# A change to a kernel

A Trainium2 kernel in raw Bass. Each change is traced through the code before it is run; then its result is given, and at the end why.

## The inputs

From the reference program:

~~~python
kernel_name = 'mk_macaron_d1_jaxref_r4_401141'
_drawn_inputs = setup_inputs
def setup_inputs(seed: int=0):
    np.random.seed(seed)
    _w = jnp.asarray
    def _L0_attn_setup():
        import jax, jax.numpy as jnp
        import numpy as np
        B, L, D, H = (2, 512, 256, 16)
        d = D // H
        key = jax.random.key(seed)
        ks = jax.random.split(key, 6)
        X = jax.random.normal(ks[0], (B, L, D), dtype=jnp.float32)
        scale = 0.02
        Wq = scale * jax.random.normal(ks[1], (D, D), dtype=jnp.float32)
        Wk = scale * jax.random.normal(ks[2], (D, D), dtype=jnp.float32)
        Wv = scale * jax.random.normal(ks[3], (D, D), dtype=jnp.float32)
        Wc = scale * jax.random.normal(ks[4], (D, D), dtype=jnp.float32)
        Ltri = scale * jax.random.normal(ks[5], (H, d, d), dtype=jnp.float32)
        return {'X': X, 'Wq': Wq, 'Wk': Wk, 'Wv': Wv, 'Wc': Wc, 'Ltri': Ltri}
    _L0_attn_in = _L0_attn_setup()
    def _L0_ffn_setup():
        import math
        import jax, jax.numpy as jnp
        import numpy as np
        TOP_K = 2
        CAP_FACTOR = 1.25
        CLAMP = 10000.0
        key = jax.random.key(seed)
        k1, k2, k3, k4, k5 = jax.random.split(key, 5)
        B, S, D, F, E = (4, 512, 256, 1024, 8)
        std = 0.02
        return {'x': jax.random.normal(k1, (B, S, D), dtype=jnp.float32), 'Wr': jax.random.normal(k2, (D, E), dtype=jnp.float32) * std, 'W1': jax.random.normal(k3, (E, D, F), dtype=jnp.float32) * std, 'W3': jax.random.normal(k4, (E, D, F), dtype=jnp.float32) * std, 'W2': jax.random.normal(k5, (E, F, D), dtype=jnp.float32) * std}
    _L0_ffn_in = _L0_ffn_setup()
    _d = {'L0_attn_X': _L0_attn_in['X'], 'L0_attn_Wq': _L0_attn_in['Wq'], 'L0_attn_Wk': _L0_attn_in['Wk'], 'L0_attn_Wv': _L0_attn_in['Wv'], 'L0_attn_Wc': _L0_attn_in['Wc'], 'L0_attn_Ltri': _L0_attn_in['Ltri'], 'L0_ffn_Wr': _L0_ffn_in['Wr'], 'L0_ffn_W1': _L0_ffn_in['W1'], 'L0_ffn_W3': _L0_ffn_in['W3'], 'L0_ffn_W2': _L0_ffn_in['W2']}
    _x0 = _d['L0_attn_X']
    _d['L0_attn_X'] = jax.random.normal(jax.random.fold_in(jax.random.key(seed), 1), (4, 2048, 256), dtype=_x0.dtype)
    del _x0
    return _d
def setup_inputs(seed=0):
    import zlib
    import numpy as np
    out = dict(_drawn_inputs(seed))
    spreads = {}
    factors = {'L0_attn_Wq': 3.036,
     'L0_attn_Wk': 2.973,
     'L0_attn_Wv': 3.026,
     'L0_attn_Wc': 2.998,
     'L0_attn_Ltri': 4.086,
     'L0_ffn_Wr': 12.063,
     'L0_ffn_W1': 3.937,
     'L0_ffn_W3': 3.898,
     'L0_ffn_W2': 3.884}
    for name, (base, spread) in spreads.items():
        noise = np.random.default_rng([zlib.crc32(name.encode()), seed]).standard_normal(out[name].shape)
        drawn = base * np.exp(spread * noise) if base else spread * noise
        out[name] = jnp.asarray(drawn.astype(out[name].dtype))
    for name, factor in factors.items():
        out[name] = (out[name] * factor).astype(out[name].dtype)
    return out
~~~

## The kernel

This version passes the check below. Parts that the changes do not touch are left out, as marked.

~~~python
from contextlib import ExitStack
import concourse.bass as bass
from concourse import mybir
F32 = mybir.dt.float32
F32R = mybir.dt.float32r
BF16 = mybir.dt.bfloat16
I32 = mybir.dt.int32
U32 = mybir.dt.uint32
ALU = mybir.AluOpType
ACT = mybir.ActivationFunctionType
AX_X = mybir.AxisListType.X
P = 128
T = 4 * 2048
D = 256
KD = D // P
E = 8
TOPK = 2
F = 1024
KF = F // P
CAP = -(-T * TOPK * 5 // (4 * E))
H = 16
HD = D // H
HH = P // HD
NC = 4
GT = NC * P
G = T // GT
GB = 2048 // GT
TS = 256
TPE = CAP // TS
# ... lines 30 to 34 left out
PIECE = WCOLS // PIECES
NR = 8
GR = T // (NR * P)
ROWS = T + TS
# ... lines 39 to 44 left out
def wait(eng, sem, value):
    if isinstance(value, int) and value <= 0:
        return
    eng.wait_ge(sem, value)
def wait_alone(eng, sem, value, passed):
    eng.wait_ge(sem, value)
    eng.sem_inc(passed, 1)
def mm3(pe, out, a, b, first, last):
    pe.matmul(out, a[0], b[0], start=first, stop=False)
    pe.matmul(out, a[0], b[1], start=False, stop=False)
    return pe.matmul(out, a[1], b[0], start=False, stop=last)
class Memory:
    def __init__(self, nc, ctx, prefix):
        self.nc, self.ctx, self.prefix = nc, ctx, prefix
    def sb(self, name, shape, dt=F32):
        return self.ctx.enter_context(self.nc.sbuf_tensor(self.prefix + name, shape, dt))
    def ps(self, name):
        return self.ctx.enter_context(self.nc.psum_tensor(self.prefix + name, [P, 512], F32))
    def sem(self, name):
        return self.ctx.enter_context(self.nc.semaphore(self.prefix + name))
def inverse_root(dve, y, seed, v):
# ... lines 66 to 69 left out
    for _ in range(3):
        s = seed.bitcast(F32)
        dve.tensor_tensor(s, y, y, ALU.mult)
        dve.drain()
        dve.scalar_tensor_tensor(s, s, -0.5, v, ALU.mult, ALU.mult)
        dve.drain()
        dve.scalar_tensor_tensor(y, s, 1.5, y, ALU.add, ALU.mult)
        dve.drain()
class Norm:
    def __init__(self, m, name, n):
        self.n = n
        self.stats = m.sb(name + "_stats", [P, n, 6])
        self.mv = m.sb(name + "_mv", [P, n, 2])
# ... lines 83 to 89 stand in the diff
        for c in range(self.n):
            dve.bn_aggr(self.mv[:, c, :], self.stats[:, c, :])
        dve.drain()
# ... lines 93 to 108 stand in the diff
        self.idx = m.sb("r_idx", [P, n, TOPK])
        self.oh = m.sb("r_oh", [P, n, TOPK, E])
        self.chosen = m.sb("r_chosen", [P, n, E], BF16)
        self.diff = m.sb("r_diff", [P, n])
        self.exp = m.sb("r_exp", [P, n])
        self.den = m.sb("r_den", [P, n])
        self.prob = m.sb("r_prob", [P, n, TOPK])
        self.pos = m.sb("r_pos", [P, n, E])
        self.ohpos = m.sb("r_ohpos", [P, n, TOPK, E])
        self.slotf = m.sb("r_slotf", [P, n, TOPK])
        self.slot = m.sb("r_slot", [P, n, TOPK], I32)
        self.row = m.sb("r_row", [P, n, TOPK], I32)
# ... lines 121 to 123 left out
        self.at = m.sb("r_at", [P, n, TOPK])
        self.entry = [m.sb(f"r_entry{b}", [P, n, TOPK, 2]) for b in range(bufs)]
        self.entry_at = [m.sb(f"r_entry_at{b}", [P, n, TOPK], I32) for b in range(bufs)]
        self.bufs = bufs
        self.more = m.sb("r_more", [P, E])
        self.seen = m.sb("r_seen", [P, E], BF16)
        self.xn_ready = m.sem("r_xn_ready")
        self.turned = m.sem("r_turned")
        self.xnT_ready = m.sem("r_xnT_ready")
        self.lg_made = m.sem("r_lg_made")
        self.diff_ready = m.sem("r_diff_ready")
        self.exp_ready = m.sem("r_exp_ready")
        self.chosen_ready = m.sem("r_chosen_ready")
        self.rank_made = m.sem("r_rank_made")
        self.rank_read = m.sem("r_rank_read")
        self.entry_ready = m.sem("r_entry_ready")
        self.entered = [m.sem(f"r_entered{b}") for b in range(bufs)]
        self.seen_ready = m.sem("r_seen_ready")
        self.count_made = m.sem("r_count_made")
# ... lines 143 to 146 left out
    def transposes(self, pe, g, xn):
        pe.wait_ge(self.xn_ready, g + 1)
        for b in range(self.n // 2):
            if b >= len(self.turn_banks):
                pe.wait_ge(self.xnT_ready, self.n // 2 * g + b + 1 - len(self.turn_banks))
            bank = self.turn_banks[b % len(self.turn_banks)]
            for c in range(2):
                for h in range(KD):
                    at = (h * 2 + c) * P
                    ins = pe.transpose(bank[:, at:at + P], xn[:, 2 * b + c, h * P:(h + 1) * P], self.k.ident[:])
            ins.then_inc(self.turned, 1)
# ... lines 158 to 163 left out
    def logits(self, pe, g):
        pe.wait_ge(self.xnT_ready, self.n // 2 * (g + 1))
        for c in range(self.n):
            at = self.LG_AT + c * E
            for h in range(KD):
                ins = pe.matmul(self.lg_bank[:, at:at + E], self.xnT[:, h, c * P:(c + 1) * P], self.k.wr[:, h, :],
                                start=(h == 0), stop=(h == KD - 1))
        ins.then_inc(self.lg_made, 1)
    def choose(self, dve, g):
        n = self.n
        dve.wait_ge(self.lg_made, g + 1)
        dve.tensor_scalar(self.lg[:], self.lg_bank[:, self.LG_AT:self.LG_AT + n * E].rearrange("p (c e) -> p c e", c=n),
                          -CLAMP, CLAMP, ALU.max, ALU.min)
        dve.drain()
        for c in range(n):
            dve.max(self.top[:, c, :], self.lg[:, c, :])
        dve.drain()
        dve.tensor_tensor(self.diff[:], self.top[:, :, 1], self.top[:, :, 0], ALU.subtract).then_inc(self.diff_ready, 1)
        for c in range(n):
            dve.max_index(self.topi[:, c, :], self.top[:, c, :], self.lg[:, c, :])
        dve.drain()
        dve.tensor_copy(self.idx[:], self.topi[:, :, 0:TOPK])
        dve.drain()
        dve.tensor_tensor(self.oh[:], self.k.expert[:].unsqueeze(1).unsqueeze(1).broadcast_to([P, n, TOPK, E]),
                          self.idx[:].unsqueeze(3).broadcast_to([P, n, TOPK, E]), ALU.is_equal)
        dve.drain()
        dve.tensor_tensor(self.chosen[:], self.oh[:, :, 0, :], self.oh[:, :, 1, :],
                          ALU.add).then_inc(self.chosen_ready, 1)
# ... lines 192 to 196 left out
    def ranks(self, pe, g):
        n, out = self.n, self.rank_out()
        pe.wait_ge(self.chosen_ready, g + 1)
# ... lines 200 to 206 left out
    def place(self, dve, g, b, entered):
        n, entry, entry_at = self.n, self.entry[b], self.entry_at[b]
        dve.wait_ge(self.rank_made, g + 1)
        dve.tensor_tensor(self.pos[:], self.rank_out(),
                          self.k.region[:].unsqueeze(1).broadcast_to([P, n, E]), ALU.add).then_inc(self.rank_read, 1)
        dve.tensor_reduce(self.more[:], self.chosen[:].rearrange("p c e -> p e c"), AX_X, ALU.add)
        dve.drain()
        dve.tensor_tensor(self.seen[:], self.seen[:], self.more[:], ALU.add).then_inc(self.seen_ready, 1)
# ... lines 215 to 230 left out
        wait(dve, self.entered[b], entered)
        token = self.k.token[:].rearrange("p (g c) -> p g c", c=n)
        token = token[:, g] if isinstance(g, int) else token[:, bass.ds(g, 1)].rearrange("p o c -> p (o c)")
        dve.tensor_copy(entry[:, :, :, 0].bitcast(I32), token.unsqueeze(2).broadcast_to([P, n, TOPK]))
        dve.tensor_scalar(entry[:, :, :, 1], self.prob[:], 0.5, None, ALU.mult)
        dve.drain()
        dve.tensor_tensor(entry_at[:], self.at[:], self.drop[:], ALU.add).then_inc(self.entry_ready, 1)
    def enter(self, pool, g, b):
        wait_alone(pool, self.entry_ready, g + 1, self.k.passed)
        for c in range(self.n):
            for j in range(TOPK):
                pool.indirect_dma_start(
                    self.table, bass.IndirectOffsetOnAxis(ap=self.entry_at[b][:, c, j:j + 1], axis=0),
                    self.entry[b][:, c, j, :], None,
                    bounds_check=SLOTS - 1, oob_is_err=False).then_inc(self.entered[b], 16)
# ... lines 246 to 256 stand in the diff
        dve.drain()
        dve.tensor_scalar(cnti, cnti, TS.bit_length() - 1, None, ALU.logical_shift_right)
        dve.drain()
        dve.tensor_scalar(cnt, cnti, 1.0, None, ALU.max)
        dve.drain()
        dve.tensor_copy(ntile[:], cnt)
        dve.tensor_tensor_scan(scan, cnt, zero, 0.0, ALU.add, ALU.add)
        dve.memset(first_tile[:, 0:1], 0.0)
        dve.drain()
        dve.tensor_copy(first_tile[:, 1:E + 1], scan)
class Setup:
    def __init__(self, m, k, inputs, bank_b, bank_m):
        self.k, self.inputs, self.pb, self.pm = k, inputs, bank_b, bank_m
        self.raw_qk = m.sb("su_raw_qk", [P, KD, 2 * D])
        self.raw_vk = m.sb("su_raw_vk", [P, KD, 2 * D])
        self.wc = m.sb("su_wc", [P, KD, D])
        self.lt = m.sb("su_lt", [P, KD, HD])
        self.low = m.sb("su_low", [P, P])
        self.lbd = m.sb("su_lbd", [P, KD, P])
        self.bbd = m.sb("su_bbd", [P, KD, P])
        self.wr_loaded, self.loads = m.sem("su_wr_loaded"), m.sem("su_loads")
        self.masks0, self.masks = m.sem("su_masks0"), m.sem("su_masks")
        self.split, self.tri_ready = m.sem("su_split"), m.sem("su_tri_ready")
        self.bbd_made, self.bbd_ready = m.sem("su_bbd_made"), m.sem("su_bbd_ready")
        self.fold_made = m.sem("su_fold_made")
    def load_router(self, q):
        q.dma_start(self.k.wr[:], self.inputs["wr"].rearrange("(k p) n -> p k n", p=P)).then_inc(self.wr_loaded, 16)
    def load(self, q):
        inputs, loads = self.inputs, self.loads
        def by_k(w):
            return w.rearrange("(k p) n -> p k n", p=P)
        q.dma_start(self.raw_qk[:, :, 0:D], by_k(inputs["wqT"])).then_inc(loads, 16)
        q.dma_start(self.raw_qk[:, :, D:2 * D], by_k(inputs["wkT"])).then_inc(loads, 16)
        q.dma_start(self.raw_vk[:, :, 0:D], by_k(inputs["wvT"])).then_inc(loads, 16)
        q.dma_start(self.raw_vk[:, :, D:2 * D], by_k(inputs["wkT"])).then_inc(loads, 16)
        q.dma_start(self.wc[:], by_k(inputs["wcT"])).then_inc(loads, 16)
        q.dma_start(self.lt[:], inputs["ltriT"].rearrange("(a h) k e -> (h k) a e", a=KD)).then_inc(loads, 16)
    def make_masks(self, pool):
# ... lines 295 to 304 left out
        pool.memset(k.ones[:], 1.0).then_inc(masks0, 1)
# ... lines 306 to 355 left out
    def fold_heads(self, pe):
        pe.wait_ge(self.tri_ready, KD)
        for a in range(KD):
            ins = pe.matmul(self.pb[:, a * P:(a + 1) * P], self.lbd[:, a, :], self.lbd[:, a, :], start=True, stop=True)
        ins.then_inc(self.bbd_made, 1)
        pe.wait_ge(self.bbd_ready, 1)
        for a in range(KD):
            ins = pe.matmul(self.pm[:, a * D:(a + 1) * D], self.bbd[:, a, :], self.wc[:, a, :], start=True, stop=True)
# ... lines 364 to 366 left out
def load_expert(sp, w, e, raw, raw_loaded, n):
    w1, w3, w2 = w
    pick = (lambda t: t[e]) if isinstance(e, int) else (lambda t: t[bass.ds(e, 1)].rearrange("o a b -> (o a) b"))
    for q in range(PIECES):
        wait(sp, raw_loaded[q % 2], 16 * (PIECES // 2 * n + q // 2))
        if q * PIECE < W2AT:
            kk, col = divmod(q * PIECE, 2 * F)
            src = pick(w1 if col < F else w3)[kk * P:(kk + 1) * P, col % F:col % F + PIECE]
# ... lines 375 to 391 left out
        xn = [m.sb(f"xn{s}", [P, NR, D]) for s in range(2)]
        zeros = m.sb("zeros", [P, D])
        unfilled = m.sb("unfilled", [P, SCOLS, 2])
        turn_banks = [m.ps(f"turn{i}") for i in range(4)]
# ... lines 396 to 398 left out
        x_loaded = [m.sem(f"x_loaded{s}") for s in range(2)]
# ... lines 400 to 405 left out
        x_g, x1_g, xn_g = (t[0:T, :].rearrange("(g c p) d -> g p c d", p=P, c=NR) for t in (x_in, x1_out, xn_out))
        def group(t, g):
            return t[g] if isinstance(g, int) else t[bass.ds(g, 1)].rearrange("o p c d -> p (o c) d")
# ... lines 409 to 417 left out
                def load(g, s):
                    sp.dma_start(xin[s][:], group(x_g, g)).then_inc(x_loaded[s], 16)
# ... lines 420 to 445 left out
                def step(g, s, i):
                    act.wait_ge(x_loaded[s], 16 * i + 16)
                    act.dma_start(group(x1_g, g), xin[s][:]).then_inc(x_copied[s], 16)
                    r.keep_xnT(act, g)
                    act.dma_start(group(xn_g, g), xn[s][:]).then_inc(xn_stored[s], 16)
                    r.weigh(act, g)
                    if isinstance(g, int) and g == 0:
                        su.high_parts(act)
# ... lines 454 to 466 left out
                def step(g, s, i, last=False):
                    r.choose(dve, g)
                    r.place(dve, g, s, 16 * NR * TOPK * i)
                    if not last:
                        ln(g + 2, s, i + 1)
                    if isinstance(g, int) and g == 0:
                        su.low_parts(dve)
# ... lines 474 to 502 left out
                def step(g, s, i):
                    r.transposes(pe, g, xn[s])
                    wait(pe, r.chosen_ready, g)
                    r.logits(pe, g)
                    wait(pe, r.rank_read, g)
                    r.ranks(pe, g)
# ... lines 509 to 517 left out
def expert_phase(nc, k, name, xn, acc, table, w, slot_a, raw, raw_loaded, tiles, loaded):
    ntile, first_tile = tiles
    with ExitStack() as ctx:
# ... lines 521 to 538 left out
        psy = m.ctx.enter_context(nc.psum_tensor(name + "psy", [P, 2, 512], F32))
# ... lines 540 to 543 left out
        x_loaded = m.sem("x_loaded")
# ... lines 545 to 570 left out
        with nc.Block() as block:
# ... lines 572 to 637 left out
            def _(pe):
                pe.nop().then_inc(x_turned, 1)
                pe.nop().then_inc(y_made, 1)
                def turn(n_loaded):
                    pe.wait_ge(x_loaded, n_loaded)
                    for half in range(KD):
                        for sub in range(2):
                            at = half * TS + sub * P
                            ins = pe.transpose(psx[:, at:at + P], xrow[:, sub, half * P:(half + 1) * P], k.ident[:])
                    ins.then_inc(x_turned, 1)
                def tile(e, s, t, g):
                    hi, lo = slots[s]
                    def wt(at):
                        return hi[:, at:at + P], lo[:, at:at + P]
                    def w2t(f):
                        at = W2AT + f * D
# ... lines 654 to 657 left out
                    for j in range(FJ):
                        pe.wait_ge(hid_ready, 4 * g + j + 1)
                        for fi in range(2):
                            f = 2 * j + fi
                            for ps, base in ((ps1[j % 2], 0), (ps3[j % 2], F)):
                                for kk in range(KD):
                                    ins = mm3(pe, ps[:, fi * TS:(fi + 1) * TS], wt(kk * 2 * F + base + f * P),
# ... lines 665 to 668 left out
                    for j in range(FJ):
                        pe.wait_ge(h_ready, 4 * g + j + 1)
                        for fi in range(2):
                            f = 2 * j + fi
                            for sub in range(2):
                                at = f * TS + sub * P
                                ins = mm3(pe, psy[:, sub, 0:D], (h[0][:, at:at + P], h[1][:, at:at + P]), w2t(f),
# ... lines 676 to 682 left out
            def _(act):
# ... lines 684 to 686 left out
                def high_x(n):
                    act.wait_ge(x_turned, n)
                    act.activation(xT[0][:], psx[:].rearrange("p (k t) -> p k t", k=KD), ACT.Copy).then_inc(x_high, 1)
                def tile(e, s, t, g):
                    if first_of(t):
                        act.wait_ge(y_made, g + 1)
                    for j in range(FJ):
# ... lines 694 to 697 left out
                        act.activation(h[0][:, j * 512:(j + 1) * 512], hid[:, j % 2, :], ACT.Copy).then_inc(h_high, 1)
# ... lines 699 to 707 left out
                    for sub in range(2):
                        ins = act.activation(yrow[:, sub, :], psy[:, sub, 0:D], ACT.Copy, scale=y_weight[:, sub:sub + 1])
                    ins.then_inc(y_kept, 1)
# ... lines 711 to 716 left out
            def _(dve):
                dve.nop().then_inc(hid_ready, 2)
                dve.nop().then_inc(w_low, PIECES)
                def low_w(e, s, q):
                    dve.wait_ge(w_high, PIECES * e + q + 1)
                    dve.tensor_tensor(piece(slots[1 - s][1], q), piece(raw, q), piece(slots[1 - s][0], q).bitcast(F32),
                                      ALU.subtract).then_inc(w_low, 1)
                def low_x(n):
                    dve.wait_ge(x_high, n)
                    dve.tensor_tensor(xT[1][:], psx[:].rearrange("p (k t) -> p k t", k=KD), xT[0][:].bitcast(F32),
                                      ALU.subtract).then_inc(x_ready, 1)
                def tile(e, s, t, g):
                    for j in range(FJ):
                        dve.wait_ge(gated, 4 * g + j + 1)
                        dve.tensor_tensor(hid[:, j % 2, :], ps3[j % 2][:], gate[:, j % 2, :],
                                          ALU.mult).then_inc(hid_ready, 1)
                        dve.wait_ge(h_high, 4 * g + j + 1)
                        at = slice(j * 512, (j + 1) * 512)
                        dve.tensor_tensor(h[1][:, at], hid[:, j % 2, :], h[0][:, at].bitcast(F32),
                                          ALU.subtract).then_inc(h_ready, 1)
                        if first_of(t):
                            for q in with_pair[j]:
                                low_w(e, s, q)
                    low_x(g + 2)
                    if first_of(t):
                        for q in range(before_y[0], PIECES):
                            low_w(e, s, q)
                low_x(1)
                experts(dve, tile)
def middle_phase(nc, k, x1_in, xn_out, x2_out, table, tiles_out):
    ntile, first_tile = tiles_out
# ... lines 748 to 778 stand in the diff
        sc_made = m.sem("sc_made")
        prob_ready = m.sem("prob_ready")
        kv_made = m.sem("kv_made")
        state_ready = m.sem("state_ready")
        fresh = m.sem("fresh")
        y_made = m.sem("y_made")
        y_high = m.sem("y_high")
        y_ready = m.sem("y_ready")
        o_made = m.sem("o_made")
        x2_ready = m.sem("x2_ready")
        x2_stored = m.sem("x2_stored")
        xn2_stored = m.sem("xn2_stored")
        vzero = m.sem("vzero")
# ... lines 792 to 801 stand in the diff
            step(1, False, False)
            with eng.Fori(2, G - 1) as g:
                step(g, False, False)
            step(G - 1, False, True)
        with nc.Block() as block:
# ... lines 807 to 827 stand in the diff
                sp.wait_ge(x2_stored, 16 * G)
                sp.wait_ge(xn2_stored, 16 * G)
# ... lines 830 to 850 stand in the diff
            def _(pe):
                def turn(g):
                    pe.wait_ge(xn_ready, g + 1)
                    for b in range(2):
                        for c in range(2):
                            for h in range(KD):
                                at = (h * 2 + c) * P
                                ins = pe.transpose(wide[b][:, at:at + P], xn[:, 2 * b + c, h * P:(h + 1) * P], k.ident[:])
                        ins.then_inc(turned, 1)
                def project_qk(g):
# ... lines 861 to 867 stand in the diff
                                      (xT[0][:, kk, :], xT[1][:, kk, :]), kk == 0, kk == KD - 1)
                        ins.then_inc(qk_made, 1)
                def project_vk(g, c):
                    wait(pe, vk_kept, 2 * (NC * g + c))
                    rows = slice(c * P, (c + 1) * P)
                    for kk in range(KD):
                        ins = mm3(pe, vk[:], (xT[0][:, kk, rows], xT[1][:, kk, rows]),
                                  (k.wvk[0][:, kk, :], k.wvk[1][:, kk, :]), kk == 0, kk == KD - 1)
                    ins.then_inc(vk_made, 1)
# ... lines 877 to 890 stand in the diff
                def update_state(g, c):
                    pe.wait_ge(vk_kept, 2 * (NC * g + c + 1))
                    wait(pe, state_ready, NC * g + c)
                    for half in range(KD):
                        ins = pe.matmul(kv[:, half * P:(half + 1) * P], kt[c % 2][:, half * P:(half + 1) * P],
                                        vdiag(c, half), start=True, stop=True)
                    ins.then_inc(kv_made, 1)
                def attend(g, c):
                    wait(pe, state_ready, NC * g + c)
                    if c == 0:
                        pe.wait_ge(fresh, g + 1)
                    wait(pe, y_ready, NC * g + c)
                    for half in range(KD):
                        out = yt[:, half * P:(half + 1) * P]
                        pe.matmul(out, state[c % 2][:, half, :], qT[:, half, c * P:(c + 1) * P], start=True, stop=False)
                        for hh in range(HH):
                            h = half * HH + hh
                            if hh % 4 == 0:
                                pe.wait_ge(prob_ready, 16 * g + 4 * c + h // 4 + 1)
                            ins = pe.matmul(out, vpad[c % 2][:, h * P:(h + 1) * P], prob[c % 2][:, h, :],
                                            start=False, stop=(hh == HH - 1))
                        ins.then_inc(y_made, 1)
                def project_out(g, c):
                    pe.wait_ge(y_ready, NC * g + c + 1)
                    wait(pe, x2_ready, NC * g + c)
                    for half in range(KD):
                        ins = mm3(pe, op[:, 0:D], (yT[0][:, half, :], yT[1][:, half, :]),
# ... lines 918 to 943 stand in the diff
                r.ranks(pe, G - 1)
                r.count(pe, G)
            @block.scalar
            def _(act):
                def keep_vk(g, c):
                    act.wait_ge(vk_made, NC * g + c + 1)
                    wait(act, y_made, KD * (NC * g + c - 1))
                    dst = vpad[c % 2]
                    for half in range(KD):
                        at = half * HH * P
                        ins = act.activation(
                            dst[:, at:at + HH * VSTEP].rearrange("p (h x) -> p h x", x=VSTEP)[:, :, 0:HD],
# ... lines 956 to 971 stand in the diff
                        act.activation(yT[0][:], yt[:, 0:KD * P].rearrange("p (a t) -> p a t", a=KD),
                                       ACT.Copy).then_inc(y_high, 1)
                        if c < NC - 1:
# ... lines 975 to 984 stand in the diff
            def _(dve):
                def mask(g, c):
                    wait(dve, y_made, KD * (NC * g + c - 1))
                    for q in range(4):
                        dve.wait_ge(sc_made, 16 * g + 4 * c + q + 1)
                        dve.tensor_tensor(prob[c % 2][:, 4 * q:4 * q + 4, :],
                                          sc[q % 2][:].rearrange("p (h t) -> p h t", h=4),
                                          k.causal[:].unsqueeze(1).broadcast_to([P, 4, P]), ALU.mult).then_inc(prob_ready, 1)
                def advance(g, c):
                    dve.wait_ge(kv_made, NC * g + c + 1)
                    dve.tensor_tensor(update[:], kv[:, 0:KD * P].rearrange("p (a t) -> p a t", a=KD),
                                      k.same_head[:].unsqueeze(1).broadcast_to([P, KD, P]), ALU.mult)
                    dve.drain()
                    wait(dve, y_made, KD * (NC * g + c))
                    dve.tensor_tensor(state[(c + 1) % 2][:], state[c % 2][:], update[:], ALU.add).then_inc(state_ready, 1)
                def low_y(g, c):
                    dve.wait_ge(y_high, NC * g + c + 1)
                    dve.tensor_tensor(yT[1][:], yt[:, 0:KD * P].rearrange("p (a t) -> p a t", a=KD),
# ... lines 1003 to 1048 stand in the diff
class Constants:
    def __init__(self, m, wr_dram):
        self.wr_dram = wr_dram
        self.ident = m.sb("ident", [P, P])
        self.before = m.sb("before", [P, P], BF16)
        self.ones = m.sb("ones", [P, P], BF16)
        self.causal = m.sb("causal", [P, P])
        self.heads = m.sb("heads", [P, HH])
        self.same_head = m.sb("same_head", [P, P])
        self.expert_i = m.sb("expert_i", [P, E], I32)
        self.region_i = m.sb("region_i", [P, E], I32)
        self.later_i = m.sb("later_i", [P, G // GB, GB], I32)
        self.token = m.sb("token", [P, T // P], I32)
        self.spare = m.sb("spare", [P, TS // P], I32)
        self.expert = m.sb("expert", [P, E])
        self.region = m.sb("region", [P, E])
        self.later = m.sb("later", [P, G])
        self.passed = m.sem("passed")
        self.wr = m.sb("wr", [P, KD, E])
        self.wqk = [m.sb(f"wqk{i}", [P, KD, 2 * D], F32R) for i in range(2)]
        self.wvk = [m.sb(f"wvk{i}", [P, KD, 2 * D], F32R) for i in range(2)]
        self.fold = [m.sb(f"fold{i}", [P, KD, D], F32R) for i in range(2)]
def macaron(nc, x, wqT, wkT, wvT, wcT, ltriT, wr, w1, w3, w2, out):
    xn = nc.dram_tensor("normed_rows", (ROWS, D), F32).ap()
    x1 = nc.dram_tensor("x1", (ROWS, D), F32).ap()
    tables = [nc.dram_tensor(f"table{i}", (SLOTS, 2), F32).ap() for i in range(2)]
    weights = (w1, w3, w2)
    with ExitStack() as ctx:
# ... lines 1077 to 1082 left out
        with ExitStack() as early:
            raw = early.enter_context(nc.sbuf_tensor("raw1", [P, WCOLS], F32))
# ... lines 1085 to 1087 left out
        with ExitStack() as late:
            raw = late.enter_context(nc.sbuf_tensor("raw2", [P, WCOLS], F32))
# ... lines 1090 to 1112 left out
~~~

## The check

Each version is built for the chip and then run in the instruction-level simulator with its race detector on. The run must end, and the outputs must be finite and agree with the reference within bounds. A version can fail by a data race, a semaphore race, a deadlock, NaN or inf, wrong values, a read of memory that it has not written, or a refusal by the build. The simulator fills memory that was never written with NaN and refuses most reads of bytes that still belong to an earlier tile.

## Change 1, to the kernel above

~~~diff
--- before.py
+++ after.py
@@ -83,7 +83,8 @@
         self.var = m.sb(name + "_var", [P, n])
         self.rstd = m.sb(name + "_rstd", [P, n])
         self.seed = m.sb(name + "_seed", [P, n], I32)
-    def run(self, dve, src, dst, done):
+        self.shift = m.sb(name + "_shift", [P, n])
+    def deviation(self, dve, src):
         for c in range(self.n):
             dve.bn_stats(self.stats[:, c, :], src(c))
         dve.drain()
@@ -93,16 +94,26 @@
         dve.tensor_scalar(self.var[:], self.mv[:, :, 1], EPS, None, ALU.add)
         dve.drain()
         inverse_root(dve, self.rstd[:], self.seed[:], self.var[:])
+    def measure(self, dve, src, done):
+        self.deviation(dve, src)
+        dve.scalar_tensor_tensor(self.shift[:], self.mv[:, :, 0], -1.0, self.rstd[:], ALU.mult, ALU.mult).then_inc(done, 1)
+    def apply(self, act, src, dst, done):
+        for c in range(self.n):
+            ins = act.activation(dst[:, c, :], src(c), ACT.Identity, scale=self.rstd[:, c:c + 1],
+                                 bias=self.shift[:, c:c + 1])
+        ins.then_inc(done, 1)
+    def run(self, dve, src, dst, done):
+        self.deviation(dve, src)
         for c in range(self.n):
             ins = dve.tensor_scalar(dst[:, c, :], src(c), self.mv[:, c, 0:1], self.rstd[:, c:c + 1],
                                     ALU.subtract, ALU.mult)
         ins.then_inc(done, 1)
 class Router:
-    LG_AT, RANK_AT = 0, 128
-    def __init__(self, m, k, n, turn_banks, lg_bank, rank_bank, table, bufs):
+    def __init__(self, m, k, n, turn_banks, lg_bank, rank_bank, table, bufs, xnT=None, at=0):
         self.k, self.n, self.table = k, n, table
         self.turn_banks, self.lg_bank, self.rank_bank = turn_banks, lg_bank, rank_bank
-        self.xnT = m.sb("r_xnT", [P, KD, n * P])
+        self.LG_AT, self.RANK_AT = at, at + n * E
+        self.xnT = m.sb("r_xnT", [P, KD, n * P]) if xnT is None else xnT
         self.lg = m.sb("r_lg", [P, n, E])
         self.top = m.sb("r_top", [P, n, 8])
         self.topi = m.sb("r_topi", [P, n, 8], U32)
@@ -246,11 +257,11 @@
     def count(self, pe, groups):
         pe.wait_ge(self.seen_ready, groups + 1)
         pe.wait_ge(self.rank_read, groups)
-        pe.matmul(self.rank_bank[:, 0:E], self.k.ones[:], self.seen[:], start=True, stop=True).then_inc(self.count_made, 1)
+        pe.matmul(self.rank_bank[:, self.RANK_AT:self.RANK_AT + E], self.k.ones[:], self.seen[:], start=True, stop=True).then_inc(self.count_made, 1)
     def tiles(self, dve, ntile, first_tile):
         cnt, cnti, scan, zero = self.lg[:, 0, :], self.topi[:, 0, :].bitcast(I32), self.lg[:, 1, :], self.lg[:, 2, :]
         dve.wait_ge(self.count_made, 1)
-        dve.tensor_scalar(cnt, self.rank_bank[:, 0:E], float(CAP), float(TS - 1), ALU.min, ALU.add)
+        dve.tensor_scalar(cnt, self.rank_bank[:, self.RANK_AT:self.RANK_AT + E], float(CAP), float(TS - 1), ALU.min, ALU.add)
         dve.memset(zero, 0.0)
         dve.drain()
         dve.tensor_copy(cnti, cnt)
@@ -748,31 +759,34 @@
     with ExitStack() as ctx:
         m = Memory(nc, ctx, "mi_")
         x1 = m.sb("x1", [P, 2, NC, D])
-        xn = m.sb("xn", [P, NC, D])
+        shared = m.sb("xn", [P, NC * D])
+        xn = shared[:].rearrange("p (c d) -> p c d", c=NC)
         xT = [m.sb("xT_hi", [P, KD, GT], F32R), m.sb("xT_lo", [P, KD, GT], F32R)]
         qT = m.sb("qT", [P, KD, GT])
-        kT = m.sb("kT", [P, KD, GT])
-        qx = [m.sb(f"qx{b}", [P, KD, HH, P]) for b in range(2)]
+        qkT = [m.sb("qkT_hi", [P, 2 * KD, GT], F32R), m.sb("qkT_lo", [P, 2 * KD, GT], F32R)]
+        qx = [[m.sb(f"qx{b}_{part}", [P, KD, HH, P], F32R) for part in ("hi", "lo")] for b in range(2)]
         vpad = [m.sb(f"vpad{b}", [P, KD * HH * P + P]) for b in range(2)]
         kt = [m.sb(f"kt{b}", [P, D]) for b in range(2)]
         prob = [m.sb(f"prob{b}", [P, H, P]) for b in range(2)]
         state = [m.sb(f"state{b}", [P, KD, P]) for b in range(2)]
         update = m.sb("update", [P, KD, P])
         yT = [m.sb("yT_hi", [P, KD, P], F32R), m.sb("yT_lo", [P, KD, P], F32R)]
-        x2 = m.sb("x2", [P, NC, D])
         xn2 = m.sb("xn2", [P, NC, D])
         sc = [m.ps("sc0"), m.ps("sc1")]
         wide = [m.ps("wide0"), m.ps("wide1")]
         vk, yt, kv, op = m.ps("vk"), m.ps("yt"), m.ps("kv"), m.ps("op")
         norm1, norm2 = Norm(m, "n1", NC), Norm(m, "n2", NC)
-        r = Router(m, k, NC, wide, wide[1], wide[1], table, 1)
+        r = Router(m, k, NC, wide, kv, kv, table, 1, xnT=shared[:].rearrange("p (h t) -> p h t", h=KD), at=KD * P)
         x_loaded = m.sem("x_loaded")
+        norm1_ready = m.sem("norm1_ready")
         xn_ready = m.sem("xn_ready")
+        norm2_ready = m.sem("norm2_ready")
         turned = m.sem("turned")
         x_high = m.sem("x_high")
         xT_ready = m.sem("xT_ready")
         qk_made = m.sem("qk_made")
-        qk_kept = m.sem("qk_kept")
+        qk_high = m.sem("qk_high")
+        qk_low = m.sem("qk_low")
         qx_ready = m.sem("qx_ready")
         vk_made = m.sem("vk_made")
         vk_kept = m.sem("vk_kept")
@@ -792,10 +806,11 @@
         x1_g, x2_g, xn_g = (t[0:T, :].rearrange("(g c p) d -> g p c d", p=P, c=NC) for t in (x1_in, x2_out, xn_out))
         def group(t, g):
             return t[g] if isinstance(g, int) else t[bass.ds(g, 1)].rearrange("o p c d -> p (o c) d")
-        def slot(g):
-            return g % 2
-        def x1_of(g, c):
-            s = slot(g)
+        def rows_of(g):
+            s = g % 2
+            return x1[:, s] if isinstance(s, int) else x1[:, bass.ds(s, 1)].rearrange("p o c d -> p (o c) d")
+        def chunk_of(g, c):
+            s = g % 2
             return x1[:, s, c, :] if isinstance(s, int) else x1[:, bass.ds(s, 1), c, :].rearrange("p o d -> p (o d)")
         def rounds(eng, step):
             step(0, True, False)
@@ -807,21 +822,21 @@
             @block.sync
             def _(sp):
                 def load(g):
-                    s = slot(g)
-                    dst = x1[:, s] if isinstance(s, int) else x1[:, bass.ds(s, 1)].rearrange("p o c d -> p (o c) d")
-                    sp.dma_start(dst, group(x1_g, g)).then_inc(x_loaded, 16)
+                    sp.dma_start(rows_of(g), group(x1_g, g)).then_inc(x_loaded, 16)
                 def store_xn2(g):
                     wait_alone(sp, r.xn_ready, g + 1, k.passed)
                     sp.dma_start(group(xn_g, g), xn2[:]).then_inc(xn2_stored, 16)
                 def step(g, first, last):
-                    if not last:
-                        wait_alone(sp, xn_ready, g + 1, k.passed)
-                        wait(sp, x2_ready, NC * g)
-                        load(g + 1)
                     if not first:
                         store_xn2(g - 1)
-                    sp.wait_ge(x2_ready, NC * g + NC)
-                    sp.dma_start(group(x2_g, g), x2[:]).then_inc(x2_stored, 16)
+                    if not last:
+                        if first:
+                            wait_alone(sp, norm1_ready, 1, k.passed)
+                        else:
+                            wait_alone(sp, x2_stored, 16 * g, k.passed)
+                        load(g + 1)
+                    wait_alone(sp, x2_ready, NC * g + NC, k.passed)
+                    sp.dma_start(group(x2_g, g), rows_of(g)).then_inc(x2_stored, 16)
                 load(0)
                 rounds(sp, step)
                 store_xn2(G - 1)
@@ -830,21 +845,28 @@
             @block.gpsimd
             def _(pool):
                 def set_out(g, c):
-                    wait(pool, sc_made, 16 * g + 4 * c - 4)
+                    wait(pool, sc_made, 4 * (NC * g + c - 1))
                     for half in range(KD):
-                        pool.wait_ge(qk_kept, 2 * KD * g + half + 1)
-                        pool.tensor_tensor(qx[c % 2][:, half],
-                                           qT[:, half, c * P:(c + 1) * P].unsqueeze(1).broadcast_to([P, HH, P]),
-                                           k.heads[:].unsqueeze(2).broadcast_to([P, HH, P]),
-                                           ALU.mult).then_inc(qx_ready, 1)
+                        pool.wait_ge(qk_high, 2 * KD * g + half + 1)
+                        pool.wait_ge(qk_low, 2 * KD * g + half + 1)
+                        for part in range(2):
+                            ins = pool.tensor_tensor(
+                                qx[c % 2][part][:, half],
+                                qkT[part][:, half, c * P:(c + 1) * P].bitcast(F32).unsqueeze(1).broadcast_to([P, HH, P]),
+                                k.heads[:].unsqueeze(2).broadcast_to([P, HH, P]), ALU.mult)
+                        ins.then_inc(qx_ready, 1)
                 def step(g, first, last):
-                    for c in range(NC):
+                    for c in range(1, NC):
                         set_out(g, c)
-                    if not first:
-                        r.enter(pool, g - 1, 0)
+                    if not (isinstance(g, int) and g < 2):
+                        r.enter(pool, g - 2, 0)
+                    if not last:
+                        set_out(g + 1, 0)
                 pool.memset(vpad[0][:], 0.0).then_inc(vzero, 1)
                 pool.memset(vpad[1][:], 0.0).then_inc(vzero, 1)
+                set_out(0, 0)
                 rounds(pool, step)
+                r.enter(pool, G - 2, 0)
                 r.enter(pool, G - 1, 0)
                 pool.wait_ge(r.entered[0], 16 * NC * TOPK * G)
             @block.tensor
@@ -861,7 +883,8 @@
                     pe.wait_ge(xT_ready, 2 * g + 2)
                     for n in range(2 * KD):
                         if n >= 2:
-                            pe.wait_ge(qk_kept, 2 * KD * g + n - 1)
+                            pe.wait_ge(qk_high, 2 * KD * g + n - 1)
+                            pe.wait_ge(qk_low, 2 * KD * g + n - 1)
                         for kk in range(KD):
                             cols = slice(n * P, (n + 1) * P)
                             ins = mm3(pe, wide[n % 2][:], (k.wqk[0][:, kk, cols], k.wqk[1][:, kk, cols]),
@@ -877,14 +900,15 @@
                 def scores(g, c):
                     for q in range(4):
                         half, u = q // 2, 16 * g + 4 * c + q
-                        if c == 0:
-                            pe.wait_ge(qk_kept, 2 * KD * g + KD + half + 1)
+                        if c == 0 and q % 2 == 0:
+                            pe.wait_ge(qk_high, 2 * KD * g + KD + half + 1)
+                            pe.wait_ge(qk_low, 2 * KD * g + KD + half + 1)
                         if q % 2 == 0:
                             pe.wait_ge(qx_ready, KD * (NC * g + c) + half + 1)
                         wait(pe, prob_ready, u - 1)
-                        pe.matmul(sc[q % 2][:], kT[:, half, c * P:(c + 1) * P],
-                                  qx[c % 2][:, half, (q % 2) * 4:(q % 2) * 4 + 4, :],
-                                  start=True, stop=True).then_inc(sc_made, 1)
+                        heads = slice((q % 2) * 4, (q % 2) * 4 + 4)
+                        mm3(pe, sc[q % 2][:], [t[:, KD + half, c * P:(c + 1) * P] for t in qkT],
+                            [t[:, half, heads, :] for t in qx[c % 2]], True, True).then_inc(sc_made, 1)
                 def vdiag(c, half):
                     at = half * HH * P
                     return vpad[c % 2][:, at:at + HH * VSTEP].rearrange("p (h x) -> p h x", x=VSTEP)[:, :, 0:HD]
@@ -918,26 +942,29 @@
                                   (k.fold[0][:, half, :], k.fold[1][:, half, :]), half == 0, half == KD - 1)
                     ins.then_inc(o_made, 1)
                 def step(g, first, last):
-                    turn(g)
-                    project_qk(g)
                     project_vk(g, 0)
                     scores(g, 0)
                     for c in range(NC):
                         update_state(g, c)
-                        if c == 3 and not first:
+                        if not first and c == 1:
+                            r.logits(pe, g - 1)
+                        if not first and c == 2:
                             r.ranks(pe, g - 1)
                         attend(g, c)
+                        if not last and c == 3:
+                            project_qk(g + 1)
                         if c < NC - 1:
                             project_vk(g, c + 1)
                             scores(g, c + 1)
                         project_out(g, c)
                         if not first and c == 0:
-                            pe.wait_ge(qk_kept, 2 * KD * g + 2 * KD)
+                            pe.wait_ge(qk_high, 2 * KD * (g + 1))
+                            pe.wait_ge(qk_low, 2 * KD * (g + 1))
                             r.transposes(pe, g - 1, xn2)
-                        if not first and c == 1:
-                            r.logits(pe, g - 1)
-                    if not first:
-                        pe.wait_ge(r.rank_read, g)
+                        if not last and c == 2:
+                            turn(g + 1)
+                turn(0)
+                project_qk(0)
                 rounds(pe, step)
                 r.transposes(pe, G - 1, xn2)
                 r.logits(pe, G - 1)
@@ -956,16 +983,29 @@
                             vk[:, half * P:(half + 1) * P].rearrange("p (h e) -> p h e", e=HD), ACT.Copy)
                     ins.then_inc(vk_kept, 1)
                     act.activation(kt[c % 2][:], vk[:, D:2 * D], ACT.Copy).then_inc(vk_kept, 1)
-                def step(g, first, last):
+                def high_x(g):
                     for b in range(2):
                         act.wait_ge(turned, 2 * g + b + 1)
                         act.activation(xT[0][:, :, b * 2 * P:(b + 1) * 2 * P],
                                        wide[b][:].rearrange("p (h t) -> p h t", h=KD), ACT.Copy).then_inc(x_high, 1)
+                def high_qk(g):
                     for n in range(2 * KD):
                         act.wait_ge(qk_made, 2 * KD * g + n + 1)
-                        dst = (qT, kT)[n // KD]
-                        act.activation(dst[:, n % KD, :], wide[n % 2][:], ACT.Copy).then_inc(qk_kept, 1)
+                        ins = act.activation(qkT[0][:, n, :], wide[n % 2][:], ACT.Copy)
+                        if n < KD:
+                            ins = act.activation(qT[:, n, :], wide[n % 2][:], ACT.Copy)
+                        ins.then_inc(qk_high, 1)
+                def norm_x1(g):
+                    act.wait_ge(norm1_ready, g + 1)
+                    norm1.apply(act, lambda c: chunk_of(g, c), xn, xn_ready)
+                def norm_x2(g):
+                    act.wait_ge(norm2_ready, g + 1)
+                    wait(act, xn2_stored, 16 * g)
+                    norm2.apply(act, lambda c: chunk_of(g, c), xn2, r.xn_ready)
+                def step(g, first, last):
                     keep_vk(g, 0)
+                    if not first:
+                        norm_x2(g - 1)
                     for c in range(NC):
                         act.wait_ge(y_made, KD * (NC * g + c + 1))
                         wait(act, o_made, NC * g + c)
@@ -975,10 +1015,21 @@
                             keep_vk(g, c + 1)
                         if not first and c == 0:
                             r.keep_xnT(act, g - 1)
+                        if not last and c == 1:
+                            wait(act, r.lg_made, g)
+                            norm_x1(g + 1)
                         if not first and c == 2:
                             r.weigh(act, g - 1)
+                        if not last and c == 2:
+                            high_x(g + 1)
+                        if not last and c == 3:
+                            high_qk(g + 1)
+                norm_x1(0)
+                high_x(0)
+                high_qk(0)
                 act.wait_ge(vzero, 2)
                 rounds(act, step)
+                norm_x2(G - 1)
                 r.keep_xnT(act, G - 1)
                 r.weigh(act, G - 1)
             @block.vector
@@ -1003,46 +1054,57 @@
                                       yT[0][:].bitcast(F32), ALU.subtract).then_inc(y_ready, 1)
                 def add_out(g, c):
                     dve.wait_ge(o_made, NC * g + c + 1)
-                    if c == 0:
-                        wait(dve, x2_stored, 16 * g)
-                    dve.tensor_tensor(x2[:, c, :], op[:, 0:D], x1_of(g, c), ALU.add).then_inc(x2_ready, 1)
-                def place(g):
-                    r.place(dve, g, 0, 16 * NC * TOPK * g)
-                def normed1(g):
-                    dve.wait_ge(x_loaded, 16 * g + 16)
-                    norm1.run(dve, lambda cc: x1_of(g, cc), xn, xn_ready)
-                def step(g, first, last):
+                    dve.tensor_tensor(chunk_of(g, c), op[:, 0:D], chunk_of(g, c), ALU.add).then_inc(x2_ready, 1)
+                def low_x(g):
                     for b in range(2):
                         dve.wait_ge(x_high, 2 * g + b + 1)
                         cols = slice(b * 2 * P, (b + 1) * 2 * P)
                         dve.tensor_tensor(xT[1][:, :, cols], wide[b][:].rearrange("p (h t) -> p h t", h=KD),
                                           xT[0][:, :, cols].bitcast(F32), ALU.subtract).then_inc(xT_ready, 1)
+                def low_qk(g):
+                    for n in range(2 * KD):
+                        dve.wait_ge(qk_high, 2 * KD * g + n + 1)
+                        dve.tensor_tensor(qkT[1][:, n, :], wide[n % 2][:], qkT[0][:, n, :].bitcast(F32),
+                                          ALU.subtract).then_inc(qk_low, 1)
+                def measure_x1(g):
+                    dve.wait_ge(x_loaded, 16 * g + 16)
+                    wait(dve, xn_ready, g)
+                    norm1.measure(dve, lambda c: chunk_of(g, c), norm1_ready)
+                def measure_x2(g):
+                    dve.wait_ge(x2_ready, NC * g + NC)
+                    wait(dve, r.xn_ready, g)
+                    norm2.measure(dve, lambda c: chunk_of(g, c), norm2_ready)
+                def place(g):
+                    r.place(dve, g, 0, 16 * NC * TOPK * g)
+                def step(g, first, last):
                     at = slice(g, g + 1) if isinstance(g, int) else bass.ds(g, 1)
                     dve.tensor_scalar(state[0][:], state[0][:], k.later[:, at], None, ALU.mult).then_inc(fresh, 1)
                     mask(g, 0)
                     if not first:
-                        normed2(g)
+                        measure_x2(g - 1)
                     for c in range(NC):
                         advance(g, c)
-                        if c == 3 and not first:
-                            place(g - 1)
                         low_y(g, c)
+                        if not last and c == 3:
+                            low_qk(g + 1)
                         if c < NC - 1:
                             mask(g, c + 1)
                         add_out(g, c)
-                        if c == 1 and not last:
-                            normed1(g + 1)
-                        if c == 2 and not first:
+                        if not last and c == 0:
+                            measure_x1(g + 1)
+                        if not first and c == 1:
                             r.choose(dve, g - 1)
-                def normed2(g):
-                    dve.wait_ge(x2_ready, NC * g)
-                    wait(dve, xn2_stored, 16 * (g - 1))
-                    norm2.run(dve, lambda c: x2[:, c, :], xn2, r.xn_ready)
+                        if not first and c == 2:
+                            place(g - 1)
+                        if not last and c == 2:
+                            low_x(g + 1)
                 dve.memset(state[0][:], 0.0)
                 r.start(dve)
-                normed1(0)
+                measure_x1(0)
+                low_x(0)
+                low_qk(0)
                 rounds(dve, step)
-                normed2(G)
+                measure_x2(G - 1)
                 r.choose(dve, G - 1)
                 place(G - 1)
                 r.tiles(dve, ntile, first_tile)
~~~

### Trace

1. Hunks in order.
 - Norm: `run` splits into `deviation`, `measure` (DVE, new `shift`) and `apply` (ACT Identity).
 - Router: `LG_AT, RANK_AT` become `at, at + n*E`, and xnT may be passed in.
 - `count`/`tiles`: rank columns move to `RANK_AT`.
 - Middle buffers: xn and xnT share one `[P, 1024]` tensor. kT and x2 go. qkT and qx gain hi/lo F32R parts. The router's lg and rank bank becomes `kv`, at=256.
 - Semaphores: norm1_ready, norm2_ready, qk_high and qk_low are new.
 - SP: reordered loads, and x2 is stored from x1's slot.
 - Pool: set_out writes two parts and runs one chunk ahead; `enter` runs one group later.
 - PE: mm3 scores, turn and project_qk one group ahead, logits after `update_state(g,1)`, ranks after `update_state(g,2)`, end wait on rank_read removed.
 - ACT and DVE: matching reorder.

2. Shared xn/xnT: can one name overwrite the other? In step g ACT runs keep_xnT(g-1) at c=0, writing xnT. PE `logits(g-1)` reads it at c=1. ACT then does `wait(act, r.lg_made, g)` before `norm_x1(g+1)`; logits(g-1) raises lg_made to exactly g. PE turn(g+1) reads xn at c=2, and ACT high_x(g+1) waits `turned` 2g+4 before any later keep_xnT(g). Step 0 waits on nothing there, but high_x(0) has already waited turned 2. Closed.

3. x1 slots. Step g loads g+1 into slot (g+1)%2, which held g-1. SP waits r.xn_ready g (norm_x2(g-1) has read the rows) and x2_stored 16g (g stores done). At g=1 that is 16. At g=0 slot 1 is unused, and the wait is norm1_ready 1. `add_out` writes in place on x1 of group g. Its earlier reader norm_x1(g) precedes turn(g) through xn_ready, then the PE chain to o_made. Closed.

4. Norm scratch. `shift`, `mv` and `rstd` are rewritten by measure_x1(g+1). ACT's apply of g raised xn_ready to g+1, while `wait(dve, xn_ready, g)` inside measure_x1(g) covers the apply of g-1. The same form holds for norm2 with r.xn_ready. `deviation` ends with the drain in inverse_root's loop before the shift operation reads rstd. (x-mean)·rstd equals x·rstd-mean·rstd. Closed.

5. qkT/qx. project_qk(g+1) follows attend(g,3) on PE, and scores(g,3) came earlier, so the old K parts and qT are read before qk_made rises. Pool's read of the old Q parts precedes qx_ready, on which scores waited. set_out(g+1,0) waits sc_made 4(4g+3) = 16g+12, meaning scores(g,2), the last reader of qx[0], is complete. For c=1, 4·(4g) covers scores(g-1,3), the last reader of qx[1]. Banks wide: n=2 waits qk_high and qk_low 4g+1, n=3 waits 4g+2. Closed.

6. Delayed enter with one entry buffer. Step g's place(g-1) waits entered 128(g-1), which needs enter(g-2). Pool reaches it after set_out(g,3), which needs sc_made 16g+8, scores(g,1) complete. That is issued at PE c=0, with mask(g,1) on DVE before place. For g=2: enter(0), place(1) waits 128. Last: place(G-1) waits 128(G-1), supplied by enter(G-2) after rounds. No cycle. Deadlock closed here.

7. Correction to step 6's labels: c=3 gives 4(4g+2) = 16g+8, and scores(g,0) and scores(g,1) supply eight increments, so scores(g,1) is right. In step 5, 16g+12 covers scores(g,0..2), also right.

8. Wide banks for turn(g+1) at c=2. The router's transposes(g-1) were read by ACT before xnT_ready, on which logits waited at c=1. In step 0, scores(0,0) waited qk_high and qk_low 4. Closed.

9. The kv bank. update_state writes columns 0-255, logits 256-287, ranks 288-319. All lie in one 2 KiB bank across all partitions. Column bytes are disjoint, and each matmul group finishes before another start in the bank, so clearing has_written bits loses nothing. The Trainium skill's PSUM page says, however, that TensorE writing a bank and quadrant while VectorE reads it is a collision even at disjoint columns, and that the hardware does not arbitrate.

10. Is PE's logits ordered against DVE's advance? PE at c=1: `update_state(g, c)` ends with `.then_inc(kv_made, 1)`, giving 4g+2, and next runs `r.logits(pe, g - 1)`, whose only wait is `self.xnT_ready` 2g from ACT. DVE `advance(g,1)` waits kv_made 4g+2 and reads `kv[:, 0:KD * P]`. At g=1: kv_made 6 releases DVE, while PE with xnT_ready 2 goes straight on to write kv[:,256:288]. PE does not wait state_ready 6 until attend(1,2)/update_state(1,2). Nothing orders the pair.

11. The other direction: DVE `choose(g-1)` at c=1 waits lg_made and o_made 4g+2, then reads kv[:,256:288]. PE after project_out(g,1) goes to update_state(g,2), waiting vk_kept 2(4g+3) and state_ready 4g+2. The latter came from advance(g,1), earlier in DVE's queue than choose. So both are released by about the same project_out, and no wait joins them. At g=1: o_made 6 releases add_out then choose, while PE writes kv with state_ready 6 already met.

12. Ranks repeat this. `r.ranks(pe, g-1)` waits chosen_ready g after update_state(g,2), but DVE raised chosen_ready before advance(g,2), so PE may write columns 288-319 while advance reads. DVE place(g-1) at c=2 reads `rank_out()` while update_state(g,3) needs only vk_kept 2(4g+4) and state_ready 4g+3. Lines 200 to 206 of ranks are left out, and a wait there could not cover choose, logits or place. Formerly logits and ranks lived in wide[1], apart from kv's readers.

13. Removed rank_read wait: place(g-1) precedes low_x(g+1) on DVE, and project_qk(g+1) waits xT_ready, so the next ranks write is after the read. Closed for bytes.

14. Space: qx adds 16 KiB and qkT less kT adds 12 KiB; x2 and xnT give back 8 KiB, a net near 20 KiB. The allocations alive around the middle phase are in omitted lines, so the total cannot be formed. It remains a risk.

15. Forecast: dependencies on bytes and progress hold, but from group 1 on kv is written by PE while DVE reads the same bank, with no ordering in four places. A PSUM bank conflict is the expected first failure; an over-full SBUF is the lesser risk.

Verdict before the run: it fails with a data race (chance of passing: 24 in 100).

### Result

The version failed with a data race.

~~~text
PsumBankConflict: PSUM bank conflict (core 0): DVE READ(mi_kv) and the earlier PE WRITE(mi_kv) both use PSUM bank 6, partitions 0-31, and nothing orders them: the earlier instruction is PE instruction #10721 and engine DVE is only synchronized with PE instructions through #10713.
Prior Instruction I-4166 :  PE Matmult out=[dt.float32@mi_kv_set+280:[[512, 128], [1, 8]]] in=[dt.float32@c_wr_set+8:[[16, 128], [1, 8]], dt.float32@mi_xn_set+896:[[1024, 128], [1, 128]]] start_tensor_calc=False stop_tensor_calc=True tile_size=(128, 128) tile_position=(0, 0)  update:S[mi_r_lg_made]++1
Current Instruction I-5720 : DVE TensorTensor wait:S[mi_kv_made]>=6 out=[dt.float32@mi_update_set:[[256, 128], [1, 256]]] in=[dt.float32@mi_kv_set:[[512, 128], [1, 256]], dt.float32@c_same_head_set:[[128, 128], [0, 2], [1, 128]]] op=AluOpType.mult 
~~~

## Trying a fix

Step 10 found it: the PE write is the last `logits` matmul, columns 280-287 of `mi_kv`, instruction #10721; the DVE read is `advance(1, 1)`, waiting `mi_kv_made` 6 and synchronized only through #10713. Steps 11 and 12 name the other three places, which need waits too.

~~~diff
--- before.py
+++ after.py
@@ -946,8 +946,14 @@
                     scores(g, 0)
                     for c in range(NC):
+                        if not first and c == 2:
+                            pe.wait_ge(r.chosen_ready, g)
+                        if not first and c == 3:
+                            pe.wait_ge(r.rank_read, g)
                         update_state(g, c)
                         if not first and c == 1:
+                            pe.wait_ge(state_ready, NC * g + 2)
                             r.logits(pe, g - 1)
                         if not first and c == 2:
+                            pe.wait_ge(state_ready, NC * g + 3)
                             r.ranks(pe, g - 1)
                         attend(g, c)
~~~

`state_ready` 4g+2 and 4g+3 put `logits` and `ranks` after the reads in `advance`; `chosen_ready` g and `rank_read` g put the next `update_state` after those in `choose` and `place`. The new risk is deadlock, but each awaited DVE step needs only PE work issued earlier, and `rank_read` rises before `place` waits for `entered`. The build already fitted SBUF. A later fault hidden by this one remains possible. Chance of passing: 85 in 100.

The patched version passed the check.

The run confirms that these waits end the conflict and close no cycle; it was not on a chip, and none of the four was tested alone. The patch cures the fault and keeps the router in `kv`. One wait orders slightly more than the rule asks: `chosen_ready` rises at the end of `choose`, while `diff_ready` already follows its read of the bank. The forecast's "needs only PE work issued earlier" is false: `measure_x1(g+1)`, ahead of `advance(g,1)` on DVE, also waits for SP's load.

## Why change 1 failed

The Trainium skill's PSUM page gives the rule: a TensorE write and a VectorE read of one bank and quadrant must be ordered, at disjoint columns too. Before the change `kv` was written by `update_state` alone, whose `state_ready` wait followed DVE's read. The router used `wide[1]`, where `chosen_ready` came before the ranks and `rank_read` before the next `turn`.

On a chip, accesses that overlap in time raise `PSUM_COLLISION`, and by that page the reader mostly gets wrong data.

The trace in hindsight. The forecast was right, and step 10 decided it.

Step 13 is false for the last trip: "project_qk(g+1) waits xT_ready, so the next ranks write is after the read". At g=G-1 neither low_x nor project_qk runs. In the failing version the order comes from `project_out(G-1,3)`, which waits for y_ready 4G, raised by a low_y after place(G-2). The step's conclusion stands, and in the patched version the rank_read wait at c=3 gives that order directly.

Step 12 touched the left-out lines of ranks. The reported conflict did not need them, but a wait there could have ordered the ranks after `advance(g,2)`, so that one pair of step 12 is not shown by the printed code. The conflicts of steps 11 and 12 were never reported, since the check stopped at the first; the patched version orders those pairs too. Step 14's doubt about space is settled: the failing version was built and reached group 1, and the patched one has the same buffers.

To carry over. When a change moves small matmul outputs into spare columns of another PSUM bank, list every reader and writer of that bank in the same 32-partition quadrants, and find what orders each pair on two different engines, whichever columns they touch.
